# A change to a kernel

A Trainium2 kernel in Tile. Each change is traced through the code before it is run; then its result is given, and at the end why.

## The inputs

The reference program's inputs, by name, type and shape:

~~~text
L0_attn_x: float32 [16, 256, 256]
L0_attn_wq_codes: float32 [256, 2048]
L0_attn_wq_scales: float32 [8, 2048]
L0_attn_bq: float32 [2048]
L0_attn_wk_codes: float32 [256, 2048]
L0_attn_wk_scales: float32 [8, 2048]
L0_attn_bk: float32 [2048]
L0_attn_wv_codes: float32 [256, 2048]
L0_attn_wv_scales: float32 [8, 2048]
L0_attn_bv: float32 [2048]
L0_attn_wo_codes: float32 [2048, 256]
L0_attn_wo_scales: float32 [64, 256]
L0_attn_bo: float32 [256]
L0_ffn_gate_weight: float32 [64, 256]
L0_ffn_Wg: float32 [64, 176, 256]
L0_ffn_Wu: float32 [64, 176, 256]
L0_ffn_Wd: float32 [64, 256, 176]
L0_ffn_Sg: float32 [352, 256]
L0_ffn_Su: float32 [352, 256]
L0_ffn_Sd: float32 [256, 352]
~~~

## The kernel

This version passes the check below. Lines that stand in the diff are not repeated here, as marked.

~~~python
import math
from contextlib import ExitStack
import concourse.bass as bass
import concourse.tile as tile
from concourse import mybir
from concourse._compat import with_exitstack
from concourse.masks import make_identity, make_upper_triangular
F32 = mybir.dt.float32
F32R = mybir.dt.float32r
I32 = mybir.dt.int32
U32 = mybir.dt.uint32
AF = mybir.ActivationFunctionType
ALU = mybir.AluOpType
AX = mybir.AxisListType
PSUM = bass.MemoryType.PSUM
P = 128
B, S, D = 16, 256, 256
NH, HD = 16, 128
FEAT = NH * HD
T = B * S
NC = T // P
DC = D // P
QB = 32
HPG = 4
NPC = NH // HPG
E, M, CAP, K = 64, 176, 96, 6
NG, TG, GS = 8, 3, 8
MH = M // 2
MS = 352
EPS = 1e-5
SC = 1.0 / math.sqrt(HD)
FLOOR = -87.3
# ... lines 33 to 38 stand in the diff
def block_kernel(ctx, tc, x, wq, sq, wk, sk, wv, sv, wo, so, bqk, bv, bo, gateT, wg, wu, wd, sgT, suT, sdT, out):
    nc = tc.nc
    x_v = x.rearrange("(c p) d -> p c d", p=P)
    out_v = out.rearrange("(c p) d -> p c d", p=P)
# ... lines 43 to 54 stand in the diff
    nc.vector.memset(eps_t, EPS)
    make_identity(nc, ident)
    def layer_stats(pool, src, n, tag):
        st = pool.tile([P, n, 6], F32, tag=f"{tag}st", name=f"{tag}st")
        mv = pool.tile([P, n, 2], F32, tag=f"{tag}mv", name=f"{tag}mv")
        for c in range(n):
            nc.vector.bn_stats(st[:, c, :], src[:, c, :])
            nc.vector.bn_aggr(mv[:, c, :], st[:, c, :])
        sd = pool.tile([P, n], F32, tag=f"{tag}sd", name=f"{tag}sd")
        rs = pool.tile([P, n], F32, tag=f"{tag}rs", name=f"{tag}rs")
        nc.scalar.activation(sd, mv[:, :, 1], AF.Sqrt, bias=eps_t)
        nc.vector.reciprocal(rs, sd)
        return mv, rs
    def attention(split):
        wt = F32R if split else F32
        nm_ = "a" if split else "b"
        ph1 = ExitStack()
        wp = ph1.enter_context(tc.tile_pool(name="wp" + nm_, bufs=1))
        cp = ph1.enter_context(tc.tile_pool(name="cp" + nm_, bufs=1))
        at = ph1.enter_context(tc.tile_pool(name="at" + nm_, bufs=2))
        ps = ph1.enter_context(tc.tile_pool(name="ps" + nm_, bufs=2, space=PSUM))
        tri = cp.tile([P, P], F32, name="tri")
        make_upper_triangular(nc, tri, diag=False)
        ones = cp.tile([P, P], F32, name="ones")
        nc.vector.memset(ones, 1.0)
        iota = cp.tile([P, E], F32, name="iota")
# ... lines 81 to 86 stand in the diff
        run = cp.tile([P, E], F32, name="run")
        nc.vector.memset(run, 0.0)
        stage = ExitStack()
# ... lines 90 to 99 stand in the diff
        nc.sync.dma_start(bqk_t, bqk)
        bv_t = cp.tile([P, NH], F32, name="bv_t")
        nc.sync.dma_start(bv_t, bv)
        FW = HPG * HD
        wqs, wks, wvs, wos = [], [], [], []
        if split:
            bits = cp.tile([P, FW], I32, name="bits")
            nc.vector.memset(bits, 0)
        def load_piece(w, codes, scale_rows, f, nm):
            c = wk2.tile([P, f], F32, tag="codes", name=f"c{nm}") if split else w
            nc.sync.dma_start(c, codes)
            s = wk2.tile([P, f], F32, tag="scale", name=f"s{nm}")
            for q in range(P // QB):
                nc.sync.dma_start(s[q * QB : (q + 1) * QB], scale_rows[q].partition_broadcast(QB))
            nc.vector.tensor_mul(w, c, s)
            if split:
                nc.vector.tensor_tensor(bits[:, 0:f], bits[:, 0:f], c.bitcast(I32), ALU.bitwise_or)
        def load_w(codes, scales, lst, nm, j):
            w = wp.tile([P, DC, FW], wt, tag=f"{nm}{j}", name=f"{nm}{j}")
            cols = slice(j * FW, (j + 1) * FW)
            for c in range(DC):
                load_piece(
                    w[:, c, :], codes[c * P : (c + 1) * P, cols],
                    [scales[c * (P // QB) + q, cols] for q in range(P // QB)], FW, f"{nm}{j}_{c}",
                )
            lst.append(w)
        def load_wo(j):
            w = wp.tile([P, HPG, D], wt, tag=f"wo{j}", name=f"wo{j}")
            for k in range(HPG):
                h = j * HPG + k
                load_piece(
                    w[:, k, :], wo[h * P : (h + 1) * P, :],
                    [so[h * (P // QB) + q, :] for q in range(P // QB)], D, f"wo{h}",
                )
            wos.append(w)
        for j in range(NPC):
            load_w(wq, sq, wqs, "wq", j)
            load_w(wk, sk, wks, "wk", j)
            load_w(wv, sv, wvs, "wv", j)
        for c in range(4, NC, 4):
# ... lines 140 to 145 stand in the diff
        nc.sync.dma_start(bo_t, bo.partition_broadcast(P))
        gate_t = cp.tile([P, DC, E], F32, name="gate_t")
        nc.sync.dma_start(gate_t, gateT.rearrange("(c p) e -> p c e", p=P))
        if split:
            sc_bits = cp.tile([P, 4, P], I32, name="sc_bits")
            for i, sv_ in enumerate((sq, sk, sv, so)):
                nc.sync.dma_start(sc_bits[:, i, :].bitcast(F32), sv_.rearrange("a b -> (a b)").rearrange("(p f) -> p f", p=P))
        def parts_of(pool, shape, tag, name, bufs):
            if not split:
                return [pool.tile(shape, F32, tag=tag, name=name, bufs=bufs)]
            return [pool.tile(shape, F32R, tag=f"{tag}{i}", name=f"{name}_{i}", bufs=bufs) for i in range(2)]
        stats = {}
        def in_stats(c0, n):
            mv, rs = layer_stats(cp, xs[:, c0 : c0 + n, :], n, f"in{c0}")
            for c in range(n):
                stats[c0 + c] = (mv[:, c, 0:1], rs[:, c : c + 1])
        xnT = {}
        def norm_in(b):
            xn = at.tile([P, 2, D], F32, tag="xn", name=f"xn{b}")
            for c in range(2):
                mean, rstd = stats[2 * b + c]
                nc.vector.tensor_scalar(xn[:, c, :], xs[:, 2 * b + c, :], mean, rstd, ALU.subtract, ALU.mult)
            pt = ps.tile([P, DC, S], F32, tag="misc", name=f"xnp{b}")
            for dc in range(DC):
                for c in range(2):
                    nc.tensor.transpose(pt[:, dc, c * P : (c + 1) * P], xn[:, c, dc * P : (dc + 1) * P], ident)
            xnT[b] = parts_of(at, [P, DC, S], "xnT", f"xnT{b}", 2)
            nc.scalar.copy(xnT[b][0], pt)
            if split:
                nc.vector.tensor_tensor(xnT[b][1], pt, xnT[b][0].bitcast(F32), ALU.subtract)
        vs = {}
        def project_v(b, j, c):
            if c == 0:
                vs[b, j] = at.tile([P, 2, FW], F32, tag="v", name=f"v{b}_{j}", bufs=2)
            pv = ps.tile([P, FW], F32, tag="misc", name=f"pv{b}_{j}_{c}")
            terms = [(x, dc) for dc in range(DC) for x in xnT[b]]
            for i, (x, dc) in enumerate(terms):
                nc.tensor.matmul(
                    pv, lhsT=x[:, dc, c * P : (c + 1) * P], rhs=wvs[j][:, dc, :],
                    start=i == 0, stop=i == len(terms) - 1,
                )
            nc.scalar.copy(vs[b, j][:, c, :], pv)
        qks, pexp, pT, oT = {}, {}, {}, {}
        def project_qk(b, h):
            j, o = h // HPG, (h % HPG) * HD
            pq = ps.tile([P, 2, S], F32, tag="qk", name=f"pq{b}_{h}")
            for m, w in enumerate((wqs[j], wks[j])):
                terms = [(x, dc) for dc in range(DC) for x in xnT[b]]
                for i, (x, dc) in enumerate(terms):
                    nc.tensor.matmul(
                        pq[:, m, :], lhsT=w[:, dc, o : o + HD], rhs=x[:, dc, :],
                        start=i == 0, stop=i == len(terms) - 1,
                    )
            qk = at.tile([P, 2, S], F32, tag="qk", name=f"qk{b}_{h}", bufs=3)
            nc.vector.tensor_tensor(qk, pq, bqk_t[:, h, :].unsqueeze(2).to_broadcast([P, 2, S]), ALU.add)
            qks[b, h] = qk
        def scores(b, h):
            qk = qks.pop((b, h))
            sc = ps.tile([P, 2, S], F32, tag="sc", name=f"sc{b}_{h}")
            for c in range(2):
                nc.tensor.matmul(sc[:, c, :], lhsT=qk[:, 0, c * P : (c + 1) * P], rhs=qk[:, 1, :], start=True, stop=True)
            nm = at.tile([P, 2], F32, tag="nm", name=f"nm{b}_{h}")
            nc.vector.tensor_reduce(nm, sc, AX.X, ALU.max, negate=True)
            nms = at.tile([P, 2], F32, tag="nms", name=f"nms{b}_{h}")
            nc.vector.tensor_scalar_mul(nms, nm, SC)
            pe = at.tile([P, 2, S], F32, tag="pe", name=f"pe{b}_{h}", bufs=3)
            ssum = at.tile([P, 2], F32, tag="ssum", name=f"ssum{b}_{h}")
            for c in range(2):
                nc.scalar.activation(
                    pe[:, c, :], sc[:, c, :], AF.Exp, bias=nms[:, c : c + 1], scale=SC, accum_out=ssum[:, c : c + 1]
                )
            rs = at.tile([P, 2], F32, tag="rsum", name=f"rsum{b}_{h}")
            nc.vector.reciprocal(rs, ssum)
            for c in range(2):
                nc.vector.tensor_scalar_mul(pe[:, c, :], pe[:, c, :], rs[:, c : c + 1])
            pexp[b, h] = pe
        def turn(b, h):
            pe = pexp.pop((b, h))
            pt = ps.tile([P, 2, S], F32, tag="pt", name=f"pt{b}_{h}", bufs=1)
            for kc in range(2):
                for c in range(2):
                    nc.tensor.transpose(pt[:, kc, c * P : (c + 1) * P], pe[:, c, kc * P : (kc + 1) * P], ident)
            pT[b, h] = at.tile([P, 2, S], F32, tag="pT", name=f"pT{b}_{h}")
            nc.scalar.copy(pT[b, h], pt)
        def weigh(b, h):
            if h == 0:
                oT[b] = parts_of(at, [P, NH, S], "oT", f"oT{b}", 1)
            t = pT.pop((b, h))
            v, o = vs[b, h // HPG], (h % HPG) * HD
            po = ps.tile([P, S], F32, tag="o", name=f"po{b}_{h}", bufs=1)
            for kc in range(2):
                nc.tensor.matmul(po, lhsT=v[:, kc, o : o + HD], rhs=t[:, kc, :], start=kc == 0, stop=kc == 1)
            nc.vector.tensor_scalar_add(oT[b][0][:, h, :], po, bv_t[:, h : h + 1])
            if split:
                nc.vector.scalar_tensor_tensor(
                    oT[b][1][:, h, :], po, bv_t[:, h : h + 1], oT[b][0][:, h, :].bitcast(F32), ALU.add, ALU.subtract
                )
        att = {}
        def project_out(b):
            g = b // 2
            if b % 2 == 0:
                att[g] = at.tile([P, CG, D], F32, tag="att", name=f"att{g}", bufs=1)
            o = oT.pop(b)
            for c in range(2):
                pp = ps.tile([P, D], F32, tag="misc", name=f"pp{b}_{c}")
                terms = [(x, h) for h in range(NH) for x in o]
                for i, (x, h) in enumerate(terms):
                    nc.tensor.matmul(
                        pp, lhsT=x[:, h, c * P : (c + 1) * P], rhs=wos[h // HPG][:, h % HPG, :],
                        start=i == 0, stop=i == len(terms) - 1,
                    )
                nc.vector.tensor_tensor(att[g][:, (b % 2) * 2 + c, :], pp, bo_t, ALU.add)
        def route(g):
            c0 = g * CG
            a = att.pop(g)
            mv, rs = layer_stats(at, a, CG, "n2")
            for c in range(CG):
                nc.vector.tensor_scalar(a[:, c, :], a[:, c, :], mv[:, c, 0:1], rs[:, c : c + 1], ALU.subtract, ALU.mult)
# ... lines 264 to 274 stand in the diff
                pt = ps.tile([P, CG * P], F32, tag="misc", name=f"hp{g}_{dc}")
                for c in range(CG):
                    nc.tensor.transpose(pt[:, c * P : (c + 1) * P], h[:, c, dc * P : (dc + 1) * P], ident)
                nc.scalar.copy(hT[:, dc, :], pt)
            nc.sync.dma_start(hT_d[:, g], hT)
            yield
            pl = ps.tile([P, CG, E], F32, tag="misc", name=f"pl{g}")
            for c in range(CG):
                for dc in range(DC):
                    nc.tensor.matmul(
                        pl[:, c, :], lhsT=hT[:, dc, c * P : (c + 1) * P], rhs=gate_t[:, dc, :],
                        start=dc == 0, stop=dc == DC - 1,
                    )
            mx = rt.tile([P, CG], F32, tag="mx", name=f"mx{g}")
            nc.vector.tensor_reduce(mx, pl, AX.X, ALU.max)
            z = rt.tile([P, CG, E], F32, tag="z", name=f"z{g}")
            nc.vector.tensor_tensor(z, pl, mx.unsqueeze(2).to_broadcast([P, CG, E]), ALU.subtract)
            ez = rt.tile([P, CG, E], F32, tag="ez", name=f"ez{g}")
            nc.scalar.activation(ez, z, AF.Exp)
            zs = rt.tile([P, CG], F32, tag="zs", name=f"zs{g}")
            nc.vector.tensor_reduce(zs, ez, AX.X, ALU.add)
            zr = rt.tile([P, CG], F32, tag="zr", name=f"zr{g}")
            nc.vector.reciprocal(zr, zs)
            yield
            gm = rt.tile([P, CG, NG], F32, tag="gm", name=f"gm{g}")
            nc.vector.tensor_reduce(gm, z.rearrange("p c (g s) -> p c g s", s=GS), AX.X, ALU.max)
            gv = rt.tile([P, CG, 8], F32, tag="gv", name=f"gv{g}")
            gi = rt.tile([P, CG, 8], U32, tag="gi", name=f"gi{g}")
            for c in range(CG):
                nc.vector.max(gv[:, c, :], gm[:, c, :])
                nc.vector.max_index(gi[:, c, :], gv[:, c, :], gm[:, c, :])
            gf = rt.tile([P, CG, TG], F32, tag="gf", name=f"gf{g}")
            nc.vector.tensor_copy(gf, gi[:, :, 0:TG])
            go = rt.tile([P, CG, TG, NG], F32, tag="go", name=f"go{g}")
            nc.vector.tensor_tensor(
                go, iota[:, 0:NG].unsqueeze(1).unsqueeze(1).to_broadcast([P, CG, TG, NG]),
                gf.unsqueeze(3).to_broadcast([P, CG, TG, NG]), ALU.is_equal,
            )
            gk = rt.tile([P, CG, NG], F32, tag="gk", name=f"gk{g}")
            nc.vector.tensor_reduce(gk, go.rearrange("p c k g -> p c g k"), AX.X, ALU.add)
            gb = rt.tile([P, CG, NG], F32, tag="gb", name=f"gb{g}")
            nc.vector.tensor_scalar(gb, gk, -FLOOR, FLOOR, ALU.mult, ALU.add)
            key = rt.tile([P, CG, E], F32, tag="key", name=f"key{g}")
            key4 = key.rearrange("p c (g s) -> p (c g) s", s=GS)
            nc.vector.scalar_tensor_tensor(
                key4, z.rearrange("p c (g s) -> p (c g) s", s=GS), FLOOR,
                gk.rearrange("p c g -> p (c g)").unsqueeze(2).to_broadcast([P, CG * NG, GS]), ALU.max, ALU.mult,
            )
            nc.vector.tensor_tensor(
                key4, key4, gb.rearrange("p c g -> p (c g)").unsqueeze(2).to_broadcast([P, CG * NG, GS]), ALU.add
            )
            yield
            kv = rt.tile([P, CG, 8], F32, tag="kv", name=f"kv{g}")
            ki = rt.tile([P, CG, 8], U32, tag="ki", name=f"ki{g}")
            for c in range(CG):
                nc.vector.max(kv[:, c, :], key[:, c, :])
# ... lines 331 to 339 stand in the diff
                kf.unsqueeze(2).to_broadcast([P, CG * K, E]), ALU.is_equal,
            )
            yield
            mk = rt.tile([P, CG, E], F32, tag="mk", name=f"mk{g}")
            nc.vector.tensor_reduce(mk, oh.rearrange("p (c k) e -> p c e k", k=K), AX.X, ALU.add)
            pp = ps.tile([P, CG, E], F32, tag="misc", name=f"pos{g}")
            for c in range(CG):
                nc.tensor.matmul(pp[:, c, :], lhsT=ones, rhs=run, start=True, stop=False)
# ... lines 348 to 356 stand in the diff
            pk = rt.tile([P, CG * K], F32, tag="pk", name=f"pk{g}")
            nc.vector.tensor_reduce(pk, oh, AX.X, ALU.add)
            pc = rt.tile([P, CG * K], F32, tag="pc", name=f"pc{g}")
# ... lines 360 to 366 stand in the diff
            si = rt.tile([P, CG * K], I32, tag="si", name=f"si{g}", bufs=2)
            nc.vector.tensor_copy(si, ov)
            for c in range(CG):
                for k in range(K):
                    ins = nc.gpsimd.indirect_dma_start(
                        out=buf_d[:, :],
                        out_offset=bass.IndirectOffsetOnAxis(ap=si[:, c * K + k : c * K + k + 1], axis=0),
                        in_=h[:, c, :], in_offset=None,
                        bounds_check=E * CAP - 1, oob_is_err=False,
# ... lines 376 to 381 stand in the diff
            project_v(0, 0, c)
        steps = [(b, h) for b in range(B) for h in range(NH)]
        n = len(steps)
        routing = []
        for i in range(n + 4):
            if i < n:
                b, h = steps[i]
                if i == 8:
                    in_stats(4, NC - 4)
                if h == 10 and b + 1 < B:
                    norm_in(b + 1)
                project_qk(b, h)
            if 1 <= i <= n:
                scores(*steps[i - 1])
            if i < n and i % 2 == 0 and i + HPG < n:
                bb, hh = steps[i + HPG]
                project_v(bb, hh // HPG, (i % HPG) // 2)
            if 2 <= i <= n + 1:
                turn(*steps[i - 2])
            if i >= 4 and i % NH == 3:
                bb = i // NH - 1
                project_out(bb)
                if bb % 2 == 1:
                    routing.append(route(bb // 2))
            if 3 <= i <= n + 2:
                weigh(*steps[i - 3])
            if routing and next(routing[0], 0) == 0:
                routing.pop(0)
        for r in routing:
            for _ in r:
                pass
        flag = None
        if split:
            nc.vector.tensor_scalar(bits, bits, LOW, None, ALU.bitwise_and)
            nc.vector.tensor_scalar(sc_bits, sc_bits, MANT, None, ALU.bitwise_and)
            f2 = cp.tile([P, 2], F32, name="f2")
            nc.vector.tensor_reduce(f2[:, 0:1], bits, AX.X, ALU.max)
            nc.vector.tensor_reduce(f2[:, 1:2], sc_bits.rearrange("p a b -> p (a b)"), AX.X, ALU.max)
            f1 = cp.tile([P, 1], F32, name="f1")
            nc.vector.tensor_reduce(f1, f2, AX.X, ALU.max)
            pf = ps.tile([1, P], F32, tag="misc", name="pf")
            nc.tensor.transpose(pf, f1, ident)
            ff = cp.tile([1, 1], F32, name="ff")
            nc.vector.tensor_reduce(ff, pf, AX.X, ALU.max)
            flag = keep.tile([1, 1], I32, name="flag")
# ... lines 427 to 566 stand in the diff
    from concourse.bass_utils import run_bass_kernel_spmd
    a = {k: np.asarray(v) for k, v in inputs.items()}
    A, F = "L0_attn_", "L0_ffn_"
    def experts_in(w):
        return w.reshape(E, M, DC, P).transpose(3, 0, 2, 1)
    arrays = {
        "x": a[A + "x"].reshape(T, D),
        "wq": a[A + "wq_codes"], "sq": a[A + "wq_scales"],
        "wk": a[A + "wk_codes"], "sk": a[A + "wk_scales"],
        "wv": a[A + "wv_codes"], "sv": a[A + "wv_scales"],
        "wo": a[A + "wo_codes"], "so": a[A + "wo_scales"],
        "bqk": np.stack([a[A + "bq"].reshape(NH, HD).T, a[A + "bk"].reshape(NH, HD).T], axis=2),
        "bv": a[A + "bv"].reshape(NH, HD).T,
        "bo": a[A + "bo"],
        "gateT": a[F + "gate_weight"].T,
        "wg": experts_in(a[F + "Wg"]),
        "wu": experts_in(a[F + "Wu"]),
        "wd": a[F + "Wd"].reshape(E, D, 2, MH).transpose(3, 0, 2, 1),
        "sgT": a[F + "Sg"].T, "suT": a[F + "Su"].T, "sdT": a[F + "Sd"].T,
    }
    arrays = {k: np.ascontiguousarray(v) for k, v in arrays.items()}
    nc = bacc.Bacc("TRN2", target_bir_lowering=False, num_devices=1)
    args = [
        nc.dram_tensor(k, v.shape, mybir.dt.from_np(v.dtype), kind="ExternalInput").ap() for k, v in arrays.items()
    ]
    args.append(nc.dram_tensor("out", (T, D), F32, kind="ExternalOutput").ap())
    with tile.TileContext(nc) as tc:
        block_kernel(tc, *args)
    r = run_bass_kernel_spmd(nc, [arrays], core_ids=[0])
    return r.results[0]["out"].reshape(B, S, D)
~~~

## The check

Each version is built for the chip and then run in the instruction-level simulator with its race detector on. The run must end, and the outputs must be finite and agree with the reference within bounds. A version can fail by a data race, a semaphore race, a deadlock, NaN or inf, wrong values, a read of memory that it has not written, or a refusal by the build. The simulator fills memory that was never written with NaN and refuses most reads of bytes that still belong to an earlier tile. Tile gives a tile its slot at its first write; tiles of one tag take their slots in the order in which the code first writes them, while other ready work may be reordered; a deadlock over slots is found when the kernel is built.

## Change 1, to the kernel above

~~~diff
--- before.py
+++ after.py
@@ -33,6 +33,9 @@
 EG = 4
 CG = 4
 MS_CH = [(0, 128), (128, 128), (256, 96)]
+RW = D + 16
+ME, MW = D + 1, D + 1 + K
+SG0 = NC // CG // 2
 LOW = 0xFFF
 MANT = 0x7FFFFF
 @with_exitstack
@@ -43,12 +46,11 @@
     dram = ctx.enter_context(tc.tile_pool(name="dram", bufs=1, space=bass.MemoryType.DRAM))
     h_d = dram.tile([T, D], F32, name="h_d")
     hT_d = dram.tile([P, NC // CG, DC, CG * P], F32, name="hT_d")
-    buf_d = dram.tile([E * CAP, D], F32, name="buf_d")
-    eo_d = dram.tile([E * CAP, D], F32, name="eo_d")
+    ovT_d = dram.tile([E, T], F32, name="ovT_d")
+    buf_d = dram.tile([E * CAP, RW], F32, name="buf_d")
+    y_ds = [dram.tile([T + CAP, D], F32, name=f"y{i}_d") for i in range(2)]
     keep = ctx.enter_context(tc.tile_pool(name="keep", bufs=1))
     xs = keep.tile([P, NC, D], F32, name="xs")
-    slots = keep.tile([P, NC, K], I32, name="slots")
-    topw = keep.tile([P, NC, 8], F32, name="topw")
     lastt = keep.tile([P, E], F32, name="lastt")
     ident = keep.tile([P, P], F32, name="ident")
     eps_t = keep.tile([P, 1], F32, name="eps_t")
@@ -81,6 +83,8 @@
         nc.gpsimd.iota(iota, [[1, E]], base=0, channel_multiplier=0, allow_small_or_imprecise_dtypes=True)
         tokid = cp.tile([P, NC], F32, name="tokid")
         nc.gpsimd.iota(tokid, [[P, NC]], base=0, channel_multiplier=1, allow_small_or_imprecise_dtypes=True)
+        toki = cp.tile([P, NC], I32, name="toki")
+        nc.gpsimd.iota(toki, [[P, NC]], base=0, channel_multiplier=1)
         far = cp.tile([P, 1], F32, name="far")
         nc.gpsimd.iota(far, [[0, 1]], base=8192, channel_multiplier=8192, allow_small_or_imprecise_dtypes=True)
         nc.vector.memset(lastt, 0.0)
@@ -90,10 +94,10 @@
         wk2 = stage.enter_context(tc.tile_pool(name="wk2" + nm_, bufs=2))
         zero = wk2.tile([P, 1024], F32, name="zero", bufs=1)
         nc.gpsimd.memset(zero, 0.0)
-        nc.gpsimd.dma_start(
-            buf_d.rearrange("(p r s) d -> p r (s d)", p=P, s=4),
-            zero.unsqueeze(1).to_broadcast([P, E * CAP // (P * 4), 1024]),
-        )
+        empty = wk2.tile([CAP, RW], F32, name="empty", bufs=1)
+        nc.gpsimd.memset(empty, 0.0)
+        nc.gpsimd.iota(empty[:, D : D + 1].bitcast(I32), [[0, 1]], base=T, channel_multiplier=1)
+        nc.gpsimd.memset(empty[:, ME : ME + K], -1.0)
         for c in range(0, 4, 2):
             nc.sync.dma_start(xs[:, c : c + 2, :], x_v[:, c : c + 2, :])
         bqk_t = cp.tile([P, NH, 2], F32, name="bqk_t")
@@ -140,6 +144,14 @@
             nc.sync.dma_start(xs[:, c : c + 4, :], x_v[:, c : c + 4, :])
         for j in range(NPC):
             load_wo(j)
+        nc.sync.dma_start(buf_d.rearrange("(e c) d -> c e d", c=CAP), empty.unsqueeze(1).to_broadcast([CAP, E, RW]))
+        for i, y_d in enumerate(y_ds):
+            r0 = (0 if i else SG0) * CG * P
+            n = (T - r0) // (P * 4)
+            nc.sync.dma_start(
+                y_d[r0:T].rearrange("(p r s) d -> p r (s d)", p=P, s=4), zero.unsqueeze(1).to_broadcast([P, n, 1024])
+            )
+            nc.sync.dma_start(y_d[T : T + CAP], zero[0:CAP, 0:D])
         stage.close()
         rt = ph1.enter_context(tc.tile_pool(name="rt" + nm_, bufs=1, reuse_waits="tile"))
         bo_t = cp.tile([P, D], F32, name="bo_t")
@@ -264,11 +276,13 @@
             x1 = xs[:, c0 : c0 + CG, :]
             nc.vector.tensor_add(x1, x1, a)
             yield
-            h = rt.tile([P, CG, D], F32, tag="h", name=f"h{g}", bufs=2)
+            h = rt.tile([P, CG, RW], F32, tag="h", name=f"h{g}", bufs=2)
             mv, rs = layer_stats(at, x1, CG, "n3")
             for c in range(CG):
-                nc.vector.tensor_scalar(h[:, c, :], x1[:, c, :], mv[:, c, 0:1], rs[:, c : c + 1], ALU.subtract, ALU.mult)
-            nc.sync.dma_start(h_d.rearrange("(c p) d -> p c d", p=P)[:, c0 : c0 + CG, :], h)
+                nc.vector.tensor_scalar(h[:, c, 0:D], x1[:, c, :], mv[:, c, 0:1], rs[:, c : c + 1], ALU.subtract, ALU.mult)
+            nc.sync.dma_start(h_d.rearrange("(c p) d -> p c d", p=P)[:, c0 : c0 + CG, :], h[:, :, 0:D])
+            nc.vector.tensor_copy(h[:, :, D].bitcast(I32), toki[:, c0 : c0 + CG])
+            nc.vector.memset(h[:, :, MW + K : RW], 0.0)
             yield
             hT = rt.tile([P, DC, CG * P], F32, tag="hT", name=f"hT{g}")
             for dc in range(DC):
@@ -331,9 +345,12 @@
                 nc.vector.max_index(ki[:, c, :], kv[:, c, :], key[:, c, :])
             ek = rt.tile([P, CG, 8], F32, tag="ek", name=f"ek{g}")
             nc.scalar.activation(ek, kv, AF.Exp)
-            nc.vector.tensor_tensor(topw[:, c0 : c0 + CG, :], ek, zr.unsqueeze(2).to_broadcast([P, CG, 8]), ALU.mult)
+            nc.vector.tensor_tensor(
+                h[:, :, MW : MW + K], ek[:, :, 0:K], zr.unsqueeze(2).to_broadcast([P, CG, K]), ALU.mult
+            )
             kf = rt.tile([P, CG * K], F32, tag="kf", name=f"kf{g}")
             nc.vector.tensor_copy(kf.rearrange("p (c k) -> p c k", k=K), ki[:, :, 0:K])
+            nc.vector.tensor_copy(h[:, :, ME : ME + K], ki[:, :, 0:K])
             oh = rt.tile([P, CG * K, E], F32, tag="oh", name=f"oh{g}")
             nc.vector.tensor_tensor(
                 oh, iota.unsqueeze(1).to_broadcast([P, CG * K, E]),
@@ -348,9 +365,9 @@
                 nc.tensor.matmul(pp[:, c, :], lhsT=tri, rhs=mk[:, c, :], start=False, stop=True)
                 nc.vector.tensor_add(run, run, mk[:, c, :])
             for c in range(CG):
-                lt = rt.tile([P, E], F32, tag="lt", name=f"lt{g}_{c}", bufs=2)
-                nc.vector.tensor_scalar_mul(lt, mk[:, c, :], tokid[:, c0 + c : c0 + c + 1])
-                nc.vector.tensor_tensor(lastt, lastt, lt, ALU.max)
+                nc.vector.scalar_tensor_tensor(
+                    lastt, mk[:, c, :], tokid[:, c0 + c : c0 + c + 1], lastt, ALU.mult, ALU.max
+                )
             yield
             oh4 = oh.rearrange("p (c k) e -> p c k e", k=K)
             nc.vector.tensor_tensor(oh4, oh4, pp.unsqueeze(2).to_broadcast([P, CG, K, E]), ALU.mult)
@@ -360,7 +377,6 @@
             nc.vector.tensor_scalar_min(pc, pk, float(CAP - 1))
             sf = rt.tile([P, CG * K], F32, tag="sf", name=f"sf{g}")
             nc.vector.scalar_tensor_tensor(sf, kf, float(CAP), pc, ALU.mult, ALU.add)
-            nc.vector.tensor_copy(slots[:, c0 : c0 + CG, :], sf.rearrange("p (c k) -> p c k", k=K))
             ov = rt.tile([P, CG * K], F32, tag="ov", name=f"ov{g}")
             nc.vector.tensor_scalar(ov, pk, float(CAP - 1), far, ALU.is_ge, ALU.mult)
             nc.vector.tensor_add(ov, ov, sf)
@@ -376,6 +392,17 @@
                     )
                     tc.declare_no_dep(ins.ins, group="scatter" + nm_, reason="no two write one row within the bound")
                     tc.add_to_no_dep_group("scatter" + nm_, ins.ins)
+            yield
+            wov = rt.tile([P, CG, E], F32, tag="wov", name=f"wov{g}")
+            nc.vector.scalar_tensor_tensor(wov, pp, float(CAP - 1), mk, ALU.is_ge, ALU.mult)
+            nc.vector.tensor_tensor(ez, ez, zr.unsqueeze(2).to_broadcast([P, CG, E]), ALU.mult)
+            nc.vector.tensor_tensor(wov, wov, ez, ALU.mult)
+            pt = ps.tile([E, CG * P], F32, tag="misc", name=f"wovp{g}")
+            for c in range(CG):
+                nc.tensor.transpose(pt[:, c * P : (c + 1) * P], wov[:, c, :], ident)
+            ovT = rt.tile([E, CG * P], F32, tag="ovT", name=f"ovT{g}")
+            nc.scalar.copy(ovT, pt)
+            nc.sync.dma_start(ovT_d[:, c0 * P : (c0 + CG) * P], ovT)
         in_stats(0, 4)
         norm_in(0)
         for c in range(2):
@@ -427,140 +454,203 @@
             nc.vector.tensor_scalar_min(flag, ff, 1.0)
         ph1.close()
         return flag
-    flag = attention(True)
-    more = nc.values_load(flag[0:1, 0:1], min_val=0, max_val=1)
-    with tc.If(more != 0):
-        attention(False)
-    with ExitStack() as ph1:
-        ps = ph1.enter_context(tc.tile_pool(name="psl", bufs=1, space=PSUM))
-        rt = ph1.enter_context(tc.tile_pool(name="rtl", bufs=1))
-        pl = ps.tile([E, P], F32, tag="misc", name="lastp")
+    def ffn(nm_):
+        ph2 = ExitStack()
+        ewp = ph2.enter_context(tc.tile_pool(name="ewp" + nm_, bufs=4, reuse_waits="tile"))
+        cp = ph2.enter_context(tc.tile_pool(name="cp2" + nm_, bufs=1, reuse_waits="tile"))
+        ep = ph2.enter_context(tc.tile_pool(name="ep" + nm_, bufs=2, reuse_waits="tile"))
+        ps = ph2.enter_context(tc.tile_pool(name="ps2" + nm_, bufs=2, space=PSUM, reuse_waits="tile"))
+        iota = cp.tile([CAP, E], F32, name="eiota")
+        nc.gpsimd.iota(iota, [[1, E]], base=0, channel_multiplier=0, allow_small_or_imprecise_dtypes=True)
+        last = cp.tile([CAP, 1], F32, name="last")
+        nc.gpsimd.iota(last, [[0, 1]], base=0, channel_multiplier=1, allow_small_or_imprecise_dtypes=True)
+        nc.vector.tensor_scalar(last, last, float(CAP - 1), None, ALU.is_equal)
+        ol = cp.tile([E, D], F32, name="ol")
+        pl = ps.tile([E, P], F32, tag="o", name="lastp")
         nc.tensor.transpose(pl, lastt, ident)
-        lf = rt.tile([E, 1], F32, tag="lf", name="lf")
+        lf = cp.tile([E, 1], F32, name="lf")
         nc.vector.tensor_reduce(lf, pl, AX.X, ALU.max)
-        li = rt.tile([E, 1], I32, tag="li", name="li")
+        li = cp.tile([E, 1], I32, name="li")
         nc.vector.tensor_copy(li, lf)
-        hl = rt.tile([E, D], F32, tag="hl", name="hl")
+        hl = cp.tile([E, D], F32, name="hl")
         nc.gpsimd.indirect_dma_start(
             out=hl, out_offset=None, in_=h_d[:, :],
             in_offset=bass.IndirectOffsetOnAxis(ap=li[:, 0:1], axis=0),
             bounds_check=T - 1, oob_is_err=False,
         )
-        nc.sync.dma_start(buf_d.rearrange("(e c) d -> e c d", c=CAP)[:, CAP - 1, :], hl)
-    ewp = ctx.enter_context(tc.tile_pool(name="ewp", bufs=3, reuse_waits="tile"))
-    cp = ctx.enter_context(tc.tile_pool(name="cp2", bufs=1, reuse_waits="tile"))
-    ep = ctx.enter_context(tc.tile_pool(name="ep", bufs=2))
-    ps = ctx.enter_context(tc.tile_pool(name="ps2", bufs=3, space=PSUM))
-    NR = EG * CAP // P
-    bufTs, wts, acts, obs = {}, {}, {}, {}
-    def load_group(g):
-        w_g = ewp.tile([P, EG, DC, M], F32, tag="wg", name=f"wg{g}")
-        nc.sync.dma_start(w_g, wg[:, g * EG : (g + 1) * EG])
-        w_u = ewp.tile([P, EG, DC, M], F32, tag="wu", name=f"wu{g}")
-        nc.sync.dma_start(w_u, wu[:, g * EG : (g + 1) * EG])
-        w_d = ewp.tile([MH, EG, 2, D], F32, tag="wd", name=f"wd{g}")
-        nc.sync.dma_start(w_d, wd[:, g * EG : (g + 1) * EG])
-        wts[g] = (w_g, w_u, w_d)
-    def turn_group(g):
-        bn = ep.tile([P, NR, D], F32, tag="bn", name=f"bn{g}", bufs=3)
-        nc.sync.dma_start(
-            bn, buf_d.rearrange("(g r p) d -> g p r d", p=P, r=NR)[g]
-        )
-        bufTs[g] = ep.tile([P, DC, EG * CAP], F32, tag="bT", name=f"bT{g}")
-        for dc in range(DC):
-            pt = ps.tile([P, EG * CAP], F32, tag="a", name=f"bp{g}_{dc}", bufs=5)
-            for r in range(NR):
-                nc.tensor.transpose(pt[:, r * P : (r + 1) * P], bn[:, r, dc * P : (dc + 1) * P], ident)
-            nc.vector.tensor_copy(bufTs[g][:, dc, :], pt)
-    def expert_in(e):
-        g, j = e // EG, e % EG
-        pg = ps.tile([MH, 4, CAP], F32, tag="a", name=f"pg{e}", bufs=5)
-        for m in range(2):
-            for mc in range(2):
+        nc.sync.dma_start(buf_d.rearrange("(e c) d -> e c d", c=CAP)[:, CAP - 1, 0:D], hl)
+        sg_t = cp.tile([P, DC, MS], F32, name="sg_t")
+        nc.sync.dma_start(sg_t, sgT.rearrange("(c p) m -> p c m", p=P))
+        su_t = cp.tile([P, DC, MS], F32, name="su_t")
+        nc.sync.dma_start(su_t, suT.rearrange("(c p) m -> p c m", p=P))
+        sd_t = cp.tile([P, len(MS_CH), D], F32, name="sd_t")
+        for i, (m0, m) in enumerate(MS_CH):
+            nc.sync.dma_start(sd_t[0:m, i, :], sdT[m0 : m0 + m, :])
+        hTs = {}
+        def load_h(g):
+            hTs[g] = ep.tile([P, DC, CG * P], F32, tag="hT", name=f"hs{g}")
+            nc.sync.dma_start(hTs[g], hT_d[:, g])
+        aTs = {}
+        def shared_in(g):
+            hT = hTs.pop(g)
+            aTs[g] = ep.tile([P, len(MS_CH), CG * P], F32, tag="aT", name=f"aT{g}")
+            for i, (m0, m) in enumerate(MS_CH):
+                pgu = []
+                for w in (sg_t, su_t):
+                    pg = ps.tile([P, CG * P], F32, tag="a", name=f"sp{g}_{i}", bufs=4)
+                    for dc in range(DC):
+                        nc.tensor.matmul(
+                            pg[0:m, :], lhsT=w[:, dc, m0 : m0 + m], rhs=hT[:, dc, :], start=dc == 0, stop=dc == DC - 1
+                        )
+                    pgu.append(pg)
+                sg = ep.tile([P, CG * P], F32, tag="ssg", name=f"ssg{g}_{i}")
+                nc.scalar.activation(sg[0:m, :], pgu[0][0:m, :], AF.Silu)
+                nc.vector.tensor_mul(aTs[g][0:m, i, :], sg[0:m, :], pgu[1][0:m, :])
+        def shared_out(po, g, c, start, stop):
+            for i, (m0, m) in enumerate(MS_CH):
+                nc.tensor.matmul(
+                    po, lhsT=aTs[g][0:m, i, c * P : (c + 1) * P], rhs=sd_t[0:m, i, :],
+                    start=start and i == 0, stop=stop and i == len(MS_CH) - 1,
+                )
+        NG_ = E // EG
+        wts, bns, bufTs, wcs, prods, acts, obs = {}, {}, {}, {}, {}, {}, {}
+        def load_group(g):
+            w_g = ewp.tile([P, EG, DC, M], F32, tag="wg", name=f"wg{g}")
+            nc.sync.dma_start(w_g, wg[:, g * EG : (g + 1) * EG])
+            w_u = ewp.tile([P, EG, DC, M], F32, tag="wu", name=f"wu{g}")
+            nc.sync.dma_start(w_u, wu[:, g * EG : (g + 1) * EG])
+            w_d = ewp.tile([MH, EG, 2, D], F32, tag="wd", name=f"wd{g}")
+            nc.sync.dma_start(w_d, wd[:, g * EG : (g + 1) * EG])
+            wts[g] = (w_g, w_u, w_d)
+        def load_buf(g):
+            bns[g] = ep.tile([CAP, EG, RW], F32, tag="bn", name=f"bn{g}", bufs=3)
+            nc.sync.dma_start(bns[g], buf_d.rearrange("(g j c) d -> g c j d", j=EG, c=CAP)[g])
+        def turn_group(g):
+            bn = bns[g]
+            bufTs[g] = ep.tile([P, DC, EG * CAP], F32, tag="bT", name=f"bT{g}")
+            for dc in range(DC):
+                pt = ps.tile([P, EG * CAP], F32, tag="a", name=f"bp{g}_{dc}", bufs=4)
+                for j in range(EG):
+                    nc.tensor.transpose(
+                        pt[:, j * CAP : (j + 1) * CAP], bn[:, j, dc * P : (dc + 1) * P], ident[0:CAP, 0:CAP]
+                    )
+                nc.vector.tensor_copy(bufTs[g][:, dc, :], pt)
+            eq = ep.tile([CAP, EG, K], F32, tag="eq", name=f"eq{g}")
+            nc.vector.tensor_tensor(
+                eq, bn[:, :, ME : ME + K],
+                iota[:, g * EG : (g + 1) * EG].unsqueeze(2).to_broadcast([CAP, EG, K]), ALU.is_equal,
+            )
+            nc.vector.tensor_tensor(eq, eq, bn[:, :, MW : MW + K], ALU.mult)
+            wcs[g] = ep.tile([CAP, EG], F32, tag="wc", name=f"wc{g}")
+            nc.vector.tensor_reduce(wcs[g], eq, AX.X, ALU.add)
+            nc.vector.tensor_scalar_add(wcs[g], wcs[g], last[:, 0:1])
+        def expert_in(e):
+            g, j = e // EG, e % EG
+            pg = ps.tile([CAP, 2, M], F32, tag="a", name=f"pg{e}", bufs=4)
+            for m in range(2):
                 for dc in range(DC):
                     nc.tensor.matmul(
-                        pg[:, m * 2 + mc, :], lhsT=wts[g][m][:, j, dc, mc * MH : (mc + 1) * MH],
-                        rhs=bufTs[g][:, dc, j * CAP : (j + 1) * CAP], start=dc == 0, stop=dc == DC - 1,
+                        pg[:, m, :], lhsT=bufTs[g][:, dc, j * CAP : (j + 1) * CAP],
+                        rhs=wts[g][m][:, j, dc, :], start=dc == 0, stop=dc == DC - 1,
                     )
-        sg = ep.tile([MH, 2, CAP], F32, tag="sg", name=f"sg{e}")
-        nc.scalar.activation(sg, pg[:, 0:2, :], AF.Silu)
-        acts[e] = ep.tile([MH, 2, CAP], F32, tag="act", name=f"act{e}")
-        nc.vector.tensor_mul(acts[e], sg, pg[:, 2:4, :])
-    def expert_out(e):
-        g, j = e // EG, e % EG
-        if j == 0:
-            obs[g] = ep.tile([CAP, EG, D], F32, tag="ob", name=f"ob{g}")
-        a = acts.pop(e)
-        po = ps.tile([CAP, D], F32, tag="o", name=f"eo{e}")
-        for mc in range(2):
-            nc.tensor.matmul(po, lhsT=a[:, mc, :], rhs=wts[g][2][:, j, mc, :], start=mc == 0, stop=mc == 1)
-        nc.scalar.copy(obs[g][:, j, :], po)
-        if j == EG - 1:
-            nc.sync.dma_start(
-                eo_d.rearrange("(g j c) d -> g c j d", j=EG, c=CAP)[g], obs.pop(g)
-            )
-    load_group(0)
-    load_group(1)
-    sg_t = cp.tile([P, DC, MS], F32, name="sg_t")
-    nc.sync.dma_start(sg_t, sgT.rearrange("(c p) m -> p c m", p=P))
-    su_t = cp.tile([P, DC, MS], F32, name="su_t")
-    nc.sync.dma_start(su_t, suT.rearrange("(c p) m -> p c m", p=P))
-    sd_t = cp.tile([P, len(MS_CH), D], F32, name="sd_t")
-    for i, (m0, m) in enumerate(MS_CH):
-        nc.sync.dma_start(sd_t[0:m, i, :], sdT[m0 : m0 + m, :])
-    turn_group(0)
-    for e in range(E + 1):
-        g, j = e // EG, e % EG
-        if e < E:
-            if j == 0 and g + 2 < E // EG:
+            sg = ep.tile([CAP, M], F32, tag="sg", name=f"sg{e}")
+            nc.scalar.activation(sg, pg[:, 0, :], AF.Silu)
+            prods[e] = ep.tile([CAP, M], F32, tag="prod", name=f"prod{e}")
+            nc.vector.tensor_mul(prods[e], sg, pg[:, 1, :])
+        def expert_turn(e):
+            a = prods.pop(e)
+            pt = ps.tile([MH, 2, CAP], F32, tag="t", name=f"ap{e}")
+            for mc in range(2):
+                nc.tensor.transpose(pt[:, mc, :], a[:, mc * MH : (mc + 1) * MH], ident[0:CAP, 0:CAP])
+            acts[e] = ep.tile([MH, 2, CAP], F32, tag="act", name=f"act{e}")
+            nc.vector.tensor_copy(acts[e], pt)
+        def expert_out(e):
+            g, j = e // EG, e % EG
+            if j == 0:
+                obs[g] = ep.tile([CAP, EG, D], F32, tag="ob", name=f"ob{g}")
+            a = acts.pop(e)
+            po = ps.tile([CAP, D], F32, tag="o", name=f"eo{e}")
+            for mc in range(2):
+                nc.tensor.matmul(po, lhsT=a[:, mc, :], rhs=wts[g][2][:, j, mc, :], start=mc == 0, stop=mc == 1)
+            nc.scalar.mul(obs[g][:, j, :], po, wcs[g][:, j : j + 1])
+            y_d = y_ds[e % 2]
+            nc.gpsimd.indirect_dma_start(
+                out=y_d[:, :], out_offset=bass.IndirectOffsetOnAxis(ap=bns[g][:, j, D : D + 1].bitcast(I32), axis=0),
+                in_=obs[g][:, j, :], in_offset=None,
+                bounds_check=T + CAP - 1, oob_is_err=True, compute_op=ALU.add,
+            )
+            if j == EG - 1:
+                nc.sync.dma_start(ol[g * EG : (g + 1) * EG, :], obs[g][CAP - 1 : CAP, :, :])
+        load_h(0)
+        load_group(0)
+        load_h(1)
+        load_group(1)
+        for g in range(SG0):
+            if g + 2 < SG0:
+                load_h(g + 2)
                 load_group(g + 2)
-            if j == 1 and g + 1 < E // EG:
-                turn_group(g + 1)
-            expert_in(e)
-        if e >= 1:
-            expert_out(e - 1)
-    for g in range(NC // CG):
-        c0 = g * CG
-        hT = ep.tile([P, DC, CG * P], F32, tag="hT", name=f"hs{g}")
-        nc.sync.dma_start(hT, hT_d[:, g])
-        aT = ep.tile([P, len(MS_CH), CG * P], F32, tag="aT", name=f"aT{g}")
-        for i, (m0, m) in enumerate(MS_CH):
-            pgu = []
-            for w in (sg_t, su_t):
-                pg = ps.tile([P, CG * P], F32, tag="a", name=f"sp{g}_{i}", bufs=5)
-                for dc in range(DC):
+            shared_in(g)
+            s = ep.tile([P, CG, D], F32, tag="y", name=f"s{g}")
+            for c in range(0, CG, 2):
+                po = ps.tile([P, 2, D], F32, tag="o", name=f"so{g}_{c}")
+                for i in range(2):
+                    shared_out(po[:, i, :], g, c + i, True, True)
+                nc.scalar.copy(s[:, c : c + 2, :], po)
+            nc.sync.dma_start(y_ds[0][g * CG * P : (g + 1) * CG * P].rearrange("(c p) d -> p c d", p=P), s)
+        load_buf(0)
+        load_buf(1)
+        turn_group(0)
+        for e in range(E + 2):
+            g, j = e // EG, e % EG
+            if e < E:
+                if j == 0 and 4 <= g + 3 < NG_:
+                    load_group(g + 3)
+                if j == 0 and g + 2 < NG_:
+                    load_buf(g + 2)
+                if j == 1 and g + 1 < NG_:
+                    turn_group(g + 1)
+                expert_in(e)
+            if 1 <= e <= E:
+                expert_turn(e - 1)
+            if e >= 2:
+                expert_out(e - 2)
+        order = [x for i in range(SG0) for x in (SG0 + i, i)]
+        load_h(order[0])
+        load_h(order[2])
+        for n, g in enumerate(order):
+            c0 = g * CG
+            if g >= SG0:
+                shared_in(g)
+                if n + 4 < len(order):
+                    load_h(order[n + 4])
+            y01 = [ep.tile([P, CG, D], F32, tag=f"y{i}", name=f"y{i}_{g}") for i in range(2)]
+            for i in range(2):
+                nc.sync.dma_start(y01[i], y_ds[i][c0 * P : (c0 + CG) * P].rearrange("(c p) d -> p c d", p=P))
+            ovT = ep.tile([E, CG * P], F32, tag="ovT", name=f"ovT{g}")
+            nc.sync.dma_start(ovT, ovT_d[:, c0 * P : (c0 + CG) * P])
+            y = ep.tile([P, CG, D], F32, tag="y", name=f"y{g}")
+            nc.gpsimd.tensor_add(y, y01[0], y01[1])
+            for c in range(0, CG, 2):
+                po = ps.tile([P, 2, D], F32, tag="o", name=f"ov{g}_{c}")
+                for i in range(2):
+                    if g >= SG0:
+                        shared_out(po[:, i, :], g, c + i, True, False)
                     nc.tensor.matmul(
-                        pg[0:m, :], lhsT=w[:, dc, m0 : m0 + m], rhs=hT[:, dc, :], start=dc == 0, stop=dc == DC - 1
+                        po[:, i, :], lhsT=ovT[:, (c + i) * P : (c + i + 1) * P], rhs=ol, start=g < SG0, stop=True
                     )
-                pgu.append(pg)
-            sg = ep.tile([P, CG * P], F32, tag="ssg", name=f"ssg{g}_{i}")
-            nc.scalar.activation(sg[0:m, :], pgu[0][0:m, :], AF.Silu)
-            nc.vector.tensor_mul(aT[0:m, i, :], sg[0:m, :], pgu[1][0:m, :])
-        y = ep.tile([P, CG, D], F32, tag="y", name=f"y{g}")
-        for c in range(CG):
-            gk = ep.tile([P, K, D], F32, tag="gk", name=f"gk{g}_{c}", bufs=6)
-            for k in range(K):
-                nc.gpsimd.indirect_dma_start(
-                    out=gk[:, k, :], out_offset=None, in_=eo_d[:, :],
-                    in_offset=bass.IndirectOffsetOnAxis(ap=slots[:, c0 + c, k : k + 1], axis=0),
-                    bounds_check=E * CAP - 1, oob_is_err=False,
-                )
-            po = ps.tile([P, D], F32, tag="o", name=f"so{g}_{c}")
-            for i, (m0, m) in enumerate(MS_CH):
-                nc.tensor.matmul(
-                    po, lhsT=aT[0:m, i, c * P : (c + 1) * P], rhs=sd_t[0:m, i, :],
-                    start=i == 0, stop=i == len(MS_CH) - 1,
-                )
-            for k in range(K):
-                nc.vector.scalar_tensor_tensor(
-                    y[:, c, :], gk[:, k, :], topw[:, c0 + c, k : k + 1], po if k == 0 else y[:, c, :],
-                    ALU.mult, ALU.add,
-                )
-        mv, rs = layer_stats(ep, y, CG, "n4")
-        for c in range(CG):
-            nc.vector.tensor_scalar(y[:, c, :], y[:, c, :], mv[:, c, 0:1], rs[:, c : c + 1], ALU.subtract, ALU.mult)
-        nc.vector.tensor_add(y, y, xs[:, c0 : c0 + CG, :])
-        nc.sync.dma_start(out_v[:, c0 : c0 + CG, :], y)
+                nc.vector.tensor_tensor(y[:, c : c + 2, :], y[:, c : c + 2, :], po, ALU.add)
+            mv, rs = layer_stats(ep, y, CG, "n4")
+            for c in range(CG):
+                nc.vector.tensor_scalar(y[:, c, :], y[:, c, :], mv[:, c, 0:1], rs[:, c : c + 1], ALU.subtract, ALU.mult)
+            nc.gpsimd.tensor_add(y, y, xs[:, c0 : c0 + CG, :])
+            nc.sync.dma_start(out_v[:, c0 : c0 + CG, :], y)
+        ph2.close()
+    flag = attention(True)
+    ffn("a")
+    more = nc.values_load(flag[0:1, 0:1], min_val=0, max_val=1)
+    with tc.If(more != 0):
+        attention(False)
+        ffn("b")
 def kernel(**inputs):
     import numpy as np
     import concourse.bacc as bacc
~~~

### Trace

1. Hunks in order.
- Constants: `RW` = 272, `ME` = 257, `MW` = 263, `SG0` = 32//4//2 = 4.
- DRAM: `buf_d` widens to [6144, 272]; `eo_d` goes; `ovT_d` [64, 4096] and two `y_ds` [4192, 256] arrive; from `keep`, `slots` and `topw` go.
- `toki`: I32 iota.
- `empty` [96, 272] in `wk2` replaces the zero fill of `buf_d`.
- Fills of `buf_d` and `y_ds` on the sync queue.
- `h` widens to 272 and carries token id, expert ids, weights.
- `lastt` update fused into one instruction.
- `route` tail: `wov`, PSUM tag "misc", `ovT`, `ovT_d`.
- `ffn`: pools `ewp` (bufs 4), `cp2`, `ep`, `ps2` with tags "a", "o", "t"; scatter-add into `y_ds`; called twice.

2. Columns of `h`. 0:256 normalised row, 256 token id, 257:263 `ki`, 263:269 weights, 269:272 the memset `h[:, :, MW + K : RW]`. All 272 columns are written before the scatter reads `h[:, c, :]`. `empty` is memset whole first; row c gets id 4096+c and expert ids -1.

3. Fills. `y_ds[0]`: r0 = 4·4·128 = 2048, n = 2048/512 = 4, rows 2048..4095 zeroed. `y_ds[1]`: r0 = 0, n = 8. Both dummy ranges 4096..4191 are zeroed. Are rows 0..2047 of `y_ds[0]` left unwritten? The `for g in range(SG0)` loop stores `s` to rows g·512..(g+1)·512 for g = 0..3 before the first `expert_out`. The local `n` is reassigned by `n = len(steps)` before the main loop.

4. Scatter-add indices. The Trainium skill, "DMA: Bandwidth & Descriptors", requires unique destination indices within one indirect DMA, and a wait between accumulating DMAs on the same bytes. For expert e the filled slots hold distinct tokens, and an empty slot c holds 4096+c. Slot 95 is never scattered, since `pk >= 95` adds `far` ≥ 8192 > 6143; it keeps id 4191 ≤ `bounds_check` 4191. The scatter-adds carry no `declare_no_dep` and all name `y_d[:, :]`, so Tile chains those on one tensor; `e % 2` puts neighbours on different tensors.

5. Values. `wcs` sums weight where the stored expert id equals g·4+j: one match for a filled row, none for -1. Row 95 gets 0 + `last` = 1, so `obs[95]` is the unweighted output of the last token `hl`, collected into `ol`. `wov` = (position ≥ 95)·`mk`·`ez`·`zr`. For a selected expert `key` = max(z, FLOOR), so `ez·zr` equals the old `topw` apart from values under e^-87. `ovT.T @ ol` then gives each overflow token weight × slot 95's output, as the old clamp did. Shared expert: groups 0..3 through `y_ds[0]`, groups 4..7 through `shared_out(..., True, False)`. Each token gets it once.

6. The `ol` DMA: destination [4, 256] on partitions 4g..4g+3, source [1, 4, 256] on partition 95. Both take partitions from dim 0 only, element counts match at 1024. Whether the builder accepts sides of different rank, the Trainium skill does not say. g = 0..15 covers all 64 rows before the final matmuls.

7. PSUM in `ffn`. "a" 4 banks (largest [128, 512] = 2048 B; `pg` 2·176·4 = 1408 B; `pt` 1536 B), "o" 2 banks ([P, 2, 256] = 2048 B), "t" 2 banks: 8 of 8. `ph1.close()` has freed the attention banks. Two groups share a bank in `pg` and `po`; each completes before the next `start`, which by the Trainium skill, "PSUM — Partial Sum Buffer", clears bits and not data. For g < 4 the lone overflow matmul has `start=True`. In `route`, `pp` holds a "misc" slot across yields; `wov` reads it before the `wovp` transposes, and the other slot serves projections meanwhile.

8. Route timing. One more `yield` gives 8 segments; a route starts every 32 steps, and `for r in routing` drains the last.

9. Slots, `ewp` bufs 4. Groups 0..3 load up front, and `shared_in` does not need them freed. At e = 4 (g = 1) `load_group(4)` needs group 0's slot; `wd0` is last read by `expert_out(3)`, traced at e = 5, after the load. Does that cycle? `expert_out(3)` needs `acts[3]`, `wcs[0]`, `obs[0]`, none of which depends on `wd4`; Tile places the load once the slot is released. Last load: g = 12, group 15.

10. Slots, "bn" bufs 3. At e = 4, `load_buf(3)` needs `bn0`, last read as scatter index at e = 5. `turn_group(3)` comes at e = 9. `wc` bufs 2: `wcs[2]` is written in `turn_group(2)` at e = 5, before `expert_out(3)` reads `wcs[0]` in the same trip. The reduce must wait for that `nc.scalar.mul`, which needs `acts[3]` from `expert_turn(3)` at e = 4, earlier on every engine, and a free "o" slot. No cycle: `expert_in(5)` uses `bufTs[1]`. `bT` 2 takes `bT0`'s slot, last read at e = 3.

11. Slots, "hT" bufs 2. `load_h(2)` precedes `shared_in(0)` and waits for `hT0`, whose readers need only `sg_t`, `su_t`, issued earlier. `order` = 4,0,5,1,6,2,7,3: preloads 4 and 5, n = 0 loads 6, n = 2 loads 7, n = 4 fails 8 < 8. Every `hTs.pop` finds its tile.

12. SBUF in `ffn`, bytes per partition. `ewp`: (5632+5632+8192)·4 = 77,824. `cp2`: about 11,300. `ep`: hT 8192, aT 12,288, ssg 4096, bn 13,056, bT 6144, sg+prod 2816, act 1536, ob 8192, y/y0/y1 24,576, ovT 4096, small about 800: about 85,800. `keep` about 33,600. Total about 208,500 against about 212,992; exact sum 77,824 + 11,328 + 85,800 + 33,632 = 208,584, some 4.3 KiB spare.

13. SBUF in `attention`. `wp` 65,536; `keep` 33,600; `at` about 71,000; `cp` about 9,500; together about 179,700. `rt`: h 8704, hT 4096, oh 6144, z/ez/key/mk/wov 5120, ovT 2048, small about 2,200: about 28,300, total about 208,000. Growth is 512 + 1024 + 2048 + 128, less `slots`, `topw`, `lt` 2304: about 1.4 KiB. It fits narrowly.

14. Operands. GpSimd `tensor_add`, memsets and iotas touch SBUF only. Each new vector instruction has at most one PSUM input (`pp`, `po`, `pg` or `pt`). The accumulate is issued from GpSimd. `nc.scalar.mul` takes a [96, 1] fp32 pointer. Index operands are 4-byte aligned I32 views. Token ids as fp32 bits are subnormal, finite, and only moved by DMA.

15. Second pass. `flag` is now read after `ffn("a")` and lives in `keep`. Inside the `If`, `attention(False)` reloads `xs`, resets `lastt` and refills `buf_d` and `y_ds`; `out` is rewritten whole.

16. Weighing. No certain fault was found in values, coverage or slots. The remaining risks are build refusals: SBUF with about 4 KiB spare, and the `ol` DMA shape. The riskiest new access is the scatter-add into `y_d`, closed by the iota `base=T, channel_multiplier=1` giving unique dummy rows and by the dependency Tile keeps on `y_d[:, :]`. The forecast is a pass.

Verdict before the run: it passes the check (chance of passing: 66 in 100).

### Result

The version passed the check. It also gave the right result on a Trainium2 chip.

## Why change 1 passed

A near version read memory that it had not written, or went out of bounds:

~~~text
RuntimeError: Attempt to read data for sbuf tensor h0_2296 (id: 412) accessed memory that's potentially conflicting with
  - zero_108 (line 95, id: 17)
~~~

From that version to this one:

~~~diff
--- before.py
+++ after.py
@@ -283,4 +283,5 @@
             nc.sync.dma_start(h_d.rearrange("(c p) d -> p c d", p=P)[:, c0 : c0 + CG, :], h[:, :, 0:D])
             nc.vector.tensor_copy(h[:, :, D].bitcast(I32), toki[:, c0 : c0 + CG])
+            nc.vector.memset(h[:, :, MW + K : RW], 0.0)
             yield
             hT = rt.tile([P, DC, CG * P], F32, tag="hT", name=f"hT{g}")
~~~

The exposed place is the widened tile `h`, now `[P, CG, RW]` with `RW` = 272. The scatter reads whole rows through `in_=h[:, c, :]`, so all 272 columns must be written under the name `h` first. The normalise writes 0:256, the `toki` copy column 256, the `ki` copy 257:263 and the weight product 263:269. Columns 269:272 carry no data, and only `nc.vector.memset(h[:, :, MW + K : RW], 0.0)` writes them.

The deciding rule is the check's own: most reads of bytes that still belong to an earlier tile are refused. The near version lacks exactly that memset. Its message names a read of `h0` over memory that conflicts with `zero`. `zero` lives in `wk2`, which `stage.close()` frees just before `rt` is opened, so the slot of `h0` takes over those bytes. The message does not name the reading instruction; it is likely the first scatter of group 0, since the store to `h_d` reads only `h[:, :, 0:D]`.

In the kernel before the change `h` was `[P, CG, D]` and the normalise covered every column.

On a chip the near version would likely do no harm (not run): the three stale columns travel by DMA into `buf_d` and `bn`, where compute reads only 0:256, 256, 257:263 and 263:269.

The trace in hindsight. Step 2 decided it: its column count of `h` found 269:272 covered by the memset before the scatter.

Step 8 miscounts: with the new `yield`, `route` has 8 of them and so 9 segments, not 8, which still end well within the 32 steps between routes. Step 12 adds correctly, but its words "exact sum" are false. Some of its terms were rounded, and `keep` recounts to 32,768 + 256 + 512 = 33,536 plus `eps_t` and `flag`, with padding guessed.

Step 13 is low at "`at` about 71,000": xn 4096, xnT 8192, v 8192, qk 6144, pe 6144, pT 4096, oT 32,768 and att 4096 already give 73,728 B, so the margin was thinner than stated. 

The pass settles the open doubts: SBUF fits, the `ol` DMA builds, no slot cycle forms, and the chip run confirms the values.

To carry over. When a tile is widened to carry extra fields and a DMA reads its whole rows, list the column range of each writer and check that the ranges cover the full width, padding included, before that read.
